# A change to a kernel

A Trainium2 kernel in raw Bass. Each change is traced through the code before it is run; then its result is given, and at the end why.

## The inputs

From the reference program:

~~~python
kernel_name = 'mk_decoder_preln_d4_seqx_r8_a0a6e4'
~~~

The reference program's inputs, by name, type and shape:

~~~text
x: float32 [16, 128, 128]
ctx_1024: float32 [16, 128, 128]
fside_SxS2_0: float32 [128, 128]
L0_attn_W_attn: float32 [128, 384]
L0_attn_W_proj: float32 [128, 128]
L0_xattn_ifgate_w: float32 [16, 384]
L0_xattn_ifgate_b: float32 [16]
L0_xattn_outnorm_w: float32 [128]
L0_ffn_w_gate: float32 [128, 8]
L0_ffn_w_noise: float32 [128, 8]
L0_ffn_Wd: float32 [8, 128, 64]
L0_ffn_bd: float32 [8, 64]
L0_ffn_Wu: float32 [8, 64, 128]
L0_ffn_bu: float32 [8, 128]
L1_attn_rotation_params: float32 [16, 8]
L1_attn_entangle_params: float32 [16, 8]
L1_xattn_ln_g: float32 [128]
L1_xattn_ln_b: float32 [128]
L1_xattn_cln_g: float32 [128]
L1_xattn_cln_b: float32 [128]
L1_xattn_Wq: float32 [128, 1024]
L1_xattn_Wkv: float32 [128, 128]
L1_xattn_Wo: float32 [1024, 128]
L1_xattn_Wff1: float32 [128, 1024]
L1_xattn_Wff2: float32 [512, 128]
L1_ffn_W1: float32 [512, 128]
L1_ffn_b1: float32 [512]
L1_ffn_W2: float32 [128, 512]
L1_ffn_b2: float32 [128]
L1_ffn_scale: float32 []
L2_attn_W_in: float32 [128, 512]
L2_attn_conv_w: float32 [256, 1, 4]
L2_attn_conv_b: float32 [256]
L2_attn_W_x: float32 [256, 96]
L2_attn_W_dt: float32 [64, 256]
L2_attn_b_dt: float32 [256]
L2_attn_A_log: float32 [256, 16]
L2_attn_D_param: float32 [256]
L2_attn_W_out: float32 [256, 128]
L2_xattn_W_q: float32 [128, 1024]
L2_xattn_W_k: float32 [128, 1024]
L2_xattn_W_v: float32 [128, 1024]
L2_xattn_W_out: float32 [1024, 128]
L2_xattn_b_out: float32 [128]
L2_ffn_w_gate: float32 [352, 128]
L2_ffn_w_up: float32 [352, 128]
L2_ffn_w_down: float32 [128, 352]
L3_attn_Wq: float32 [128, 512]
L3_attn_bq: float32 [512]
L3_attn_Wk: float32 [128, 512]
L3_attn_bk: float32 [512]
L3_attn_Wv: float32 [128, 512]
L3_attn_bv: float32 [512]
L3_attn_Wo: float32 [512, 128]
L3_attn_bo: float32 [128]
L3_attn_alpha: float32 [8, 64]
L3_attn_aug_param: float32 [1, 8, 64]
L3_attn_ln_scale: float32 [128]
L3_attn_ln_bias: float32 [128]
L3_xattn_w: float32 [1, 1, 128]
L3_xattn_u: float32 [1, 1, 128]
L3_ffn_gate_w: float32 [14, 128]
L3_ffn_w1: float32 [14, 128, 256]
L3_ffn_b1: float32 [14, 256]
L3_ffn_w2: float32 [14, 256, 128]
L3_ffn_b2: float32 [14, 128]
~~~

## The kernel

This version passes the check below. Parts that the changes do not touch are left out, as marked.

~~~python
from contextlib import ExitStack
import numpy as np
import concourse.bass as bass
from concourse import mybir
from concourse.alu_op_type import AluOpType as ALU
F32 = mybir.dt.float32
BF16 = mybir.dt.bfloat16
U32 = mybir.dt.uint32
I32 = mybir.dt.int32
ACT = mybir.ActivationFunctionType
AX = mybir.AxisListType
P = 128
NB = 16
D = 128
QUAD = 4
NQ = NB // QUAD
TOK = NB * P
QT = QUAD * P
FP4 = 16
FP4_LINKS = 8
# ... lines 21 to 27 stand in the diff
    "l1_attn": dict(rot=(128, 1), ent=(128, 1)),
    "l1_xattn": dict(ln_g=(128, 1), ln_b=(128, 1), cln_g=(128, 1), cln_b=(128, 1), wq=(128, 1024), wkk=(128, 128),
                     wv=(128, 64), wo=(128, 1024), wff1=(128, 1024), wff2=(128, 512)),
    "l1_ffn": dict(w1=(128, 512), b1=(128, 4), w2=(128, 512), b2=(128, 128), scale=(128, 1)),
    "l2_mamba": dict(w_in=(128, 512), conv_w=(128, 8), conv_b=(128, 2), w_x=(128, 256), w_bc=(128, 192), w_dt=(128, 256),
                     b_dt=(128, 2), a_log=(128, 32), d_skip=(128, 2), w_out=(128, 256)),
    "l2_xattn": dict(wq=(128, 1024), wk=(128, 1024), wv=(128, 1024), wo=(128, 1024), b_out=(1, 128), bias=(128, 128)),
    "l2_ffn": dict(wg=(128, 384), wu=(128, 384), wd=(128, 352)),
    "l3_attn": dict(wq=(128, 512), wk=(128, 512), wv=(128, 512), bq=(128, 4), bk=(128, 4), bv=(128, 4),
                    wo=(128, 512), bo=(1, 128), alpha=(128, 4), aug=(128, 4), ln_scale=(128, 128),
                    ln_bias=(128, 128), heads=(128, 32)),
    "l3_rwkv": dict(w=(128, 1), u=(128, 1)),
    "l3_moe": dict(gate=(128, 14), w1=(128, 3584), b1=(128, 28), w2=(128, 3584), b2=(14, 128)),
# ... lines 41 to 44 left out
    for name, (rows, cols) in LAYOUT[group].items():
# ... lines 46 to 48 left out
def full(G, group, name):
    _, lo, hi = spans(group)[0][name]
# ... lines 51 to 53 left out
def after(eng, sem, value):
    if whole(value) and value <= 0:
        return
    eng.wait_ge(sem, value)
def heads4(ap):
    return ap.rearrange("p (h k) -> p h k", h=4)
def along(ap, shape):
    return ap.unsqueeze(len(ap.shape)).broadcast_to(shape)
# ... lines 62 to 68 left out
class Scope:
    def __init__(self, nc, G, tag):
        self.nc, self.G, self.tag, self.stack, self.sems = nc, G, tag, ExitStack(), []
# ... lines 72 to 77 left out
    def sb(self, name, shape, dt=F32):
        return self.stack.enter_context(self.nc.sbuf_tensor(f"{self.tag}_{name}", shape, dt))
    def sem(self, name):
        handle = self.nc.alloc_semaphore(f"{self.tag}_{name}")
        self.sems.append(handle)
        return handle
# ... lines 84 to 93 left out
class Link:
    def __init__(self, eng, sem, base=0):
        self.eng, self.sem, self.base, self.n = eng, sem, base, 0
    def __call__(self, ins):
        self.n += 1
        ins.then_inc(self.sem, 1)
        self.eng.wait_ge(self.sem, self.base + self.n)
    def note(self, ins):
        self.n += 1
        ins.then_inc(self.sem, 1)
    def catch(self):
        self.eng.wait_ge(self.sem, self.base + self.n)
def row_stats(nc, s, src, eps, twice=False):
# ... lines 107 to 115 left out
    own, ready, rstd, exponent = s.sem("stats_own"), s.sem("var_ready"), s.sem("rstd"), s.sem("exponent")
    def stats_of(dve, half):
        bs = slice(HALF * half, HALF * (half + 1))
        link = Link(dve, own, (HALF + 6) * half)
# ... lines 120 to 142 left out
        link = Link(pool, own_pool, 5 * half)
# ... lines 144 to 152 left out
    link = Link(dve, own)
# ... lines 154 to 162 left out
def scales(nc, pool, own, done, G, bs, eps, twice):
    rs, rs2, var, neg_half = G.rs[:, bs], G.rs2[:, bs], G.var[:, bs], G.neg_half[:, bs]
    power = nc.gpsimd.tensor_tensor(rs, rs, neg_half, ALU.pow)
    if not twice:
        power.then_inc(done, 1)
        return
    link = Link(pool, own)
    link(power)
    link(nc.gpsimd.tensor_tensor(rs2, rs, rs, ALU.mult))
    link(nc.gpsimd.tensor_tensor(rs2, rs2, var, ALU.mult))
    link(nc.gpsimd.tensor_scalar(rs2, rs2, eps, None, ALU.add))
    link(nc.gpsimd.tensor_tensor(rs2, rs2, neg_half, ALU.pow))
    nc.gpsimd.tensor_tensor(rs, rs, rs2, ALU.mult).then_inc(done, 1)
def normal(ops, G, b):
    return ops.tensor_scalar(G.xn[:, b, :], G.x[:, b, :], G.mean[:, b:b + 1], G.rs[:, b:b + 1], ALU.subtract, ALU.mult)
class Ahead:
    def __init__(self, nc, G, s, first=NB - QUAD, twice=False, eps=1e-5):
        self.nc, self.G, self.first, self.twice, self.eps = nc, G, first, twice, eps
        self.seen, self.own, self.own_pool = s.sem("ahead_seen"), s.sem("ahead_own"), s.sem("ahead_own_pool")
        self.ready, self.scaled = s.sem("ahead_ready"), s.sem("ahead_scaled")
        self.applied = 0
        G.begun = self
# ... lines 185 to 189 left out
    def scales(self, pool):
        pool.wait_ge(self.ready, 1)
        scales(self.nc, pool, self.own_pool, self.scaled, self.G, slice(0, self.first), self.eps, self.twice)
    def apply(self, eng, ops, n):
        eng.wait_ge(self.scaled, 1)
        for b in range(self.applied, self.applied + n):
            normal(ops, self.G, b)
        self.applied += n
# ... lines 198 to 206 left out
class Rest:
    def __init__(self, nc, G, s, begun):
        self.nc, self.G, self.first, self.applied, self.twice, self.eps = nc, G, begun.first, begun.applied, begun.twice, begun.eps
        self.own, self.own_pool, self.ready, self.scaled = (s.sem(n) for n in ("rest_own", "rest_own_pool", "rest_ready", "rest_scaled"))
        self.normed = s.sem("rest_normed0"), s.sem("rest_normed1")
        self.bs = slice(self.first, NB)
    def variances(self, dve):
        variances(self.nc, dve, self.own, self.ready, self.G, self.bs, self.eps, self.twice)
    def scales(self, pool):
        pool.wait_ge(self.ready, 1)
        scales(self.nc, pool, self.own_pool, self.scaled, self.G, self.bs, self.eps, self.twice)
# ... lines 218 to 231 left out
def layernorm(nc, G, tag, weights, src=None, outT=None, eps=1e-5, gT=None, bT=None, also=None, also_act=None,
              also_pool=None, fetch=None, more=(), twice=False):
# ... lines 234 to 236 left out
        src, begun, G.begun = (lambda b: G.x[:, b, :]), G.begun, None
    first, G.started = not G.started, True
    spent, G.spent = G.spent, []
    for handle in G.cleared:
        nc.release_semaphore(handle)
    G.cleared = []
    with Scope(nc, G, f"ln_{tag}") as s:
# ... lines 244 to 259 left out
        def _(dve):
            if begun is None:
                for half in range(2):
                    if first:
                        dve.wait_ge(G.loaded[f"x{half}"], 16)
# ... lines 265 to 279 left out
            if also:
                dve.wait_ge(G.loaded[weights], 16)
# ... lines 282 to 296 left out
        def _(pe):
            if first:
                pe.wait_ge(G.loaded["const"], 16)
# ... lines 300 to 308 left out
        def _(act):
            if also_act:
                also_act(act)
            if weights and gT is not None:
                act.wait_ge(G.loaded[weights], 16)
            for q in range(NQ):
                act.wait_ge(turned, q + 1)
                dst, bank = outT[:, q * QUAD:(q + 1) * QUAD, :], heads4(G.ps[:, q, :])
                if gT is None:
                    nc.scalar.copy(dst, bank).then_inc(stored, 1)
# ... lines 319 to 327 stand in the diff
def wide_attention(nc, G, cfg):
    U, DV = 4, 64
    T_LAG, V_LAG = 3, 4
    STEPS = NB * U
    SCALE = DV ** -0.5
    chunks = 8 if cfg.own_keys else 1
    n_proj = len(cfg.proj)
    VS = 3
    ON_ACT = 4 if cfg.own_keys else 2
    with Scope(nc, G, cfg.tag) as s:
        q_sb = s.sb("q", [P, 2, 8, P])
        k_sb = s.sb("k", [P, 2, chunks, P])
        v_sb = s.sb("v", [P, VS, 1024 if cfg.own_keys else DV])
        biased = s.sb("biased", [P, 2, 512]) if cfg.bias else None
# ... lines 342 to 348 left out
        (b_made, b_set, x_ready, p_made, q_set, k_set, v_set, scored, bias_added, maxed, exped, row_summed, inverted, normed, turned,
         copied, summed, o_copied, out_made, added) = (s.sem(n) for n in (
             "b_made", "b_set", "x_ready", "p_made", "q_set", "k_set", "v_set", "scored", "bias_added", "maxed", "exped", "row_summed",
             "inverted", "normed", "turned", "copied", "summed", "o_copied", "out_made", "added"))
        ahead = Ahead(nc, G, s) if cfg.ahead else None
        T_BANK, O_BANK, RING = 4, 5, (6, 7)
        names = [name for name, *_ in cfg.proj]
        N_Q, N_K, N_V = 2, sum(n[0] == "k" for n in names), sum(n[0] in "v" or n == "kv" for n in names)
# ... lines 357 to 371 left out
        def wait_taken(eng, m):
# ... lines 373 to 376 left out
            sem, per = dict(q=(q_set, N_Q), k=(k_set, N_K), v=(v_set, N_V), o=(added, 1))[kind]
            earlier = 0 if name == "out" else sum(other[0] == kind for other in names[:names.index(name)])
            eng.wait_ge(sem, per * b + earlier + 1)
# ... lines 380 to 462 left out
        def take(eng, me, n, name, b):
# ... lines 464 to 467 left out
            eng.wait_ge(p_made, n_proj * b + n + 1)
# ... lines 469 to 484 left out
        def take_o(act, t):
            b, u = t // U, t % U
            half = u // 2
            act.wait_ge(summed, t + 1)
# ... lines 489 to 491 left out
        def _(act):
# ... lines 493 to 497 left out
            for t in range(STEPS + V_LAG + 1):
                v = t - V_LAG - 1
                if 0 <= v < STEPS and v % 2 == 1:
                    take_o(act, v)
                if t < STEPS:
# ... lines 503 to 505 left out
                    after(act, turned, t - 3)
                    if ON_ACT < 4:
                        after(act, inverted, t - 3)
                    for g in range(4):
                        values = biased[:, t % 2, g * P:(g + 1) * P] if cfg.bias else S_of(t)[:, g // 2, (g % 2) * P:(g % 2 + 1) * P]
# ... lines 511 to 516 stand in the diff
                take(dve, "V", n, name, 0)
            for t in range(STEPS + V_LAG + 3):
                if t < STEPS:
                    dve.wait_ge(scored, t + 1)
                    after(dve, exped, t - 1)
                    if cfg.bias:
                        nc.vector.tensor_tensor(biased[:, t % 2, :].rearrange("p (b n) -> p b n", b=2), S_of(t),
                                                cfg.bias(t % U).rearrange("p (b n) -> p b n", b=2), ALU.add).then_inc(bias_added, 1)
                        dve.wait_ge(bias_added, t + 1)
                        nc.vector.tensor_reduce(neg_max[:, t % 2, :], heads4(biased[:, t % 2, :]), AX.X, ALU.max, negate=True)\
# ... lines 527 to 543 left out
                if T_LAG <= t < STEPS + T_LAG:
                    v = t - T_LAG
                    dve.wait_ge(turned, v + 1)
                    after(dve, summed, v - 1)
                    nc.vector.tensor_copy(probsT[:, v % 2, :, :], heads4(G.ps[:, T_BANK, :])).then_inc(copied, 1)
                if 1 <= t < STEPS + 1:
                    v = t - 1
                    dve.wait_ge(exped, v + 1)
                    if ON_ACT < 4:
                        nc.vector.tensor_reduce(row_sum[:, v % 4, ON_ACT:], probs[:, v % 4, ON_ACT:, :], AX.X, ALU.add).then_inc(row_summed, 1)
                        dve.wait_ge(row_summed, v + 1)
                    after(dve, normed, v - 1)
# ... lines 556 to 561 stand in the diff
                pool.wait_ge(b_set, 1)
            for t in range(STEPS):
                if cfg.b_out is not None and t % (U * QUAD) == 2:
                    q = t // (U * QUAD)
                    x = G.x[:, q * QUAD:(q + 1) * QUAD, :]
                    nc.gpsimd.tensor_tensor(x, x, b_rows[:].unsqueeze(1).broadcast_to([P, QUAD, P]), ALU.add).then_inc(x_ready, 1)
# ... lines 568 to 573 stand in the diff
                    ahead.apply(pool, nc.gpsimd, 3)
def narrow_attention(nc, G, tag, w=None, q_scale=None):
    H, DH, U, VP = 16, 8, 2, 32
    SCALE = DH ** -0.5
    STEPS = NB * U
# ... lines 579 to 583 left out
    with Scope(nc, G, tag) as s:
# ... lines 585 to 597 left out
        (masked, p_made, p_taken, q_set, v_set, k_ready, scored, maxed, exped, row_summed, row_inverted, evened, turned, copied, summed,
         o_copied, o_turned, inverted, normed, out_made, added) = (s.sem(n) for n in (
             "masked", "p_made", "p_taken", "q_set", "v_set", "k_ready", "scored", "maxed", "exped", "row_summed", "row_inverted",
             "evened", "turned", "copied", "summed", "o_copied", "o_turned", "inverted", "normed", "out_made", "added"))
        ahead = Ahead(nc, G, s, twice=not projected)
        DONE = OUT_LAG + U * ahead.first
        O_BANK, X_BANK = 6, 7
        Q, K, V, E = (slice(n * P, (n + 1) * P) for n in range(4))
# ... lines 606 to 613 left out
        def _(pe):
            def project(b):
# ... lines 616 to 618 left out
                nc.tensor.matmul(G.ps[:, X_BANK, Q], w["wq"], tokens, start=True, stop=True)
                nc.tensor.matmul(G.ps[:, X_BANK, K], w["wk"], tokens, start=True, stop=True)
                nc.tensor.matmul(G.ps[:, X_BANK, V], tokens, w["wv"], start=True, stop=True).then_inc(p_made, 1)
# ... lines 622 to 665 left out
                        mm = nc.tensor.matmul(G.ps[:, X_BANK, E], oT[:, b % 2, i, :], w["wo"][:, i * P:(i + 1) * P],
                                              start=i == 0, stop=i == 3, skip_group_check=True)
# ... lines 668 to 692 left out
        def _(act):
# ... lines 694 to 712 left out
            for t in range(STEPS + V_LAG + 1):
                b, s_ = at(t)
                if t < STEPS:
# ... lines 716 to 719 left out
                    for g in range(8):
                        total = row_sum[:, t % 2, g:g + 1] if projected and g < ON_ACT else None
                        ins = nc.scalar.activation(probs[:, t % 4, g, :], S_of(t)[:, g * P:(g + 1) * P], ACT.Exp,
                                                   bias=neg_max[:, t % 2, g:g + 1], accum_out=total)
# ... lines 724 to 729 left out
        def _(dve):
# ... lines 731 to 754 left out
            heads = G.c["heads"].rearrange("p (r i) -> p i r", r=4)
# ... lines 756 to 760 left out
            for t in range(STEPS + OUT_LAG + 1):
# ... lines 762 to 768 left out
                if T_LAG <= t < STEPS + T_LAG:
# ... lines 770 to 772 left out
                    if projected:
                        nc.vector.tensor_tensor(probsT[:, v % 2, :, :], by_head(T_all, 8),
                                                G.c["decay"].unsqueeze(1).broadcast_to([P, 8, P]), ALU.mult).then_inc(copied, 1)
# ... lines 776 to 785 left out
        def _(pool):
            def keys(b):
# ... lines 788 to 793 left out
                if not projected:
                    nc.gpsimd.tensor_tensor(q_sb[:, b % 2, :], source, q_scale.broadcast_to([P, P]), ALU.mult).then_inc(q_set, 1)
                nc.gpsimd.tensor_tensor(k_one[:, b % 2, :, :], source.unsqueeze(1).broadcast_to([P, 4, P]),
                                        along(mask4[:], [P, 4, P]), ALU.mult).then_inc(k_ready, 1)
# ... lines 798 to 802 left out
            for t in range(STEPS + OUT_LAG + 1):
                b, s_ = at(t)
                if projected and 0 < t <= STEPS:
# ... lines 806 to 808 left out
                    nc.gpsimd.tensor_tensor(part, part, along(row_recip[:, v % 2, :], [P, 8, P]), ALU.mult).then_inc(evened, 1)
                if s_ == 0 and b + 1 < NB:
                    keys(b + 1)
                if t == DONE:
                    ahead.scales(pool)
                if t > DONE and ahead.applied < ahead.first:
                    ahead.apply(pool, nc.gpsimd, 2)
def l0_attn(nc, G):
    layernorm(nc, G, "l0_attn", "l0_attn")
    narrow_attention(nc, G, "l0_attn", w=G.w["l0_attn"])
def l1_attn(nc, G):
    w = G.w["l1_attn"]
    with Scope(nc, G, "l1_attn_in") as s:
        q_scale = s.sb("q_scale", [P, 1])
        own = s.sem("own")
        def prepare(dve):
            nc.vector.scalar_tensor_tensor(q_scale[:], w["rot"], 8 ** -0.5, w["ent"], ALU.mult, ALU.mult).then_inc(own, 1)
# ... lines 826 to 910 stand in the diff
        made, gated, multiplied, out_made, added = (s.sem(n) for n in ("made", "gated", "multiplied", "out_made", "added"))
        ahead = Ahead(nc, G, s)
        block = s.block()
        @block.tensor
        def _(pe):
            def up(q, cs):
                for c in cs:
                    after(pe, multiplied, CH * q + c - 1)
                    for bank, chunk in ((2 * (c % 2), CH + c), (2 * (c % 2) + 1, c)):
                        mm = nc.tensor.matmul(G.ps[:, bank, :], w["wff1"][:, chunk * P:(chunk + 1) * P],
                                              G.xnT[:, bass.ds(q * QUAD, QUAD), :], start=True, stop=True)
# ... lines 922 to 947 left out
        @block.vector
        def _(dve):
            def body(q):
                for c in range(CH):
                    dve.wait_ge(gated, CH * q + c + 1)
# ... lines 953 to 968 stand in the diff
            for b in range(NB - QUAD, NB):
# ... lines 970 to 1017 stand in the diff
                x = G.x[:, quad, :]
                nc.gpsimd.tensor_tensor(x, x, w["b2"].unsqueeze(1).broadcast_to([P, QUAD, P]), ALU.add).then_inc(biased, 1)
            ahead.scales(pool)
            ahead.apply(pool, nc.gpsimd, 4)
        @block.tensor
        def _(pe):
            def prepare(q):
                pe.wait_ge(placed, 2 * q + 1)
                after(pe, near_set, q)
                after(pe, even_set, q)
                after(pe, rows_set, q)
                quad = slice(q * QUAD, (q + 1) * QUAD)
                for c in range(CH):
                    nc.tensor.matmul(near_ps[32 * c:32 * c + QUAD, :], G.xnT[:, quad, 2 + 2 * c], G.xnT[:, quad, :], start=True, stop=True)
                for c in range(CH):
                    nc.tensor.matmul(even_ps[32 * c:32 * c + QUAD, :], G.xnT[:, quad, 1 + 2 * c], G.c["ident"], start=True, stop=True)
                for j in range(QUAD):
                    mm = nc.tensor.matmul(rows_ps[32 * j:32 * j + 32, :], even_at[:, q * QUAD + j, :],
                                          QUARTER.unsqueeze(1).broadcast_to([P, 4, 32]), start=True, stop=True)
                mm.then_inc(prepared, 1)
            def up(q):
# ... lines 1039 to 1042 left out
                pe.wait_ge(near_set, q + 1)
                pe.wait_ge(even_set, q + 1)
# ... lines 1045 to 1047 left out
                mm.then_inc(h_made, 1)
            def down(q):
                out = G.ps[:, OUT[q % 2], :]
                pe.wait_ge(placed, 2 * q + 2)
                after(pe, z_set, q)
                pe.wait_ge(rows_set, min(q + 2, NQ))
                for r in range(ROWS):
                    pe.wait_ge(gelued, CH * q + r + 1)
# ... lines 1056 to 1059 left out
                mm.then_inc(z_made, 1)
# ... lines 1061 to 1065 left out
                pe.wait_ge(z_set, q + 1)
                pe.wait_ge(rows_set, q + 1)
# ... lines 1068 to 1130 left out
def l2_xattn(nc, G):
    w = G.w["l2_xattn"]
    with Scope(nc, G, "l2_xattn_in") as s:
        bias = s.sb("bias", [P, 16, P])
        own = s.sem("own")
        def prepare(dve):
            for i in range(16):
                nc.vector.tensor_scalar(bias[:, i, :], w["bias"], 2.0 ** -(wide_head(i // 4, i % 4) + 1), None, ALU.mult)\
                  .then_inc(own, 1)
        layernorm(nc, G, "l2_xattn", "l2_xattn", also=prepare)
        wide_attention(nc, G, Wide(
            tag="l2_xattn", kvT=G.ctxT, own_keys=True,
            proj=[("q0", 0, "A"), ("k0", 0, "V"), ("q1", 1, "A"), ("k1", 2, "V"), ("v0", 2, "A"), ("v1", 3, "A")],
            w=dict(q=w["wq"], k=w["wk"], v=w["wv"], o=w["wo"]), b_out=w["b_out"],
            ahead=True, bias=lambda u: bias[:, 4 * u:4 * u + 4, :].rearrange("p h k -> p (h k)")))
def top_two(nc, dve, own, G, logits, top8, work, gates, n):
    link = Link(dve, own)
# ... lines 1148 to 1151 left out
    same, rank, more, keep = (work[:, j, :, :] for j in range(4))
# ... lines 1153 to 1158 left out
    flat = lambda a: a.rearrange("p b e -> p (b e)")
# ... lines 1160 to 1167 left out
def l0_moe(nc, G):
    w = G.w["l0_moe"]
    E, CH = 8, 4
    layernorm(nc, G, "l0_moe", "l0_moe")
    with Scope(nc, G, "l0_moe") as s:
# ... lines 1173 to 1182 left out
        sel_e, bu = full(G, "const", "sel_e"), full(G, "l0_moe", "bu")
# ... lines 1184 to 1188 left out
        ahead = Ahead(nc, G, s)
# ... lines 1190 to 1296 left out
def l0_mlstm(nc, G):
    w = G.w["l0_mlstm"]
    H, DH, CAP, EPS = 8, 16, 15.0, 5e-5
# ... lines 1300 to 1305 left out
        wq, wkv = s.sb("wq", [P, 2, 160]), s.sb("wkv", [P, 2, 160])
# ... lines 1307 to 1319 left out
        decay = s.sb("decay", [P, 2, H, P])
        weights = s.sb("weights", [P, 2, H, P])
        o_sb = s.sb("o", [P, 2, 2, P])
        den, ms = (s.sb(n, [P, 2, H]) for n in ("den", "ms"))
# ... lines 1324 to 1334 left out
        def prepare(dve):
            link = Link(dve, prepared)
            link.note(nc.vector.memset(wq[:], 0.0))
            link.note(nc.vector.memset(wkv[:], 0.0))
            link.catch()
            wg = w["wg"].rearrange("p (a g h) -> p a g h", a=3, g=2)
            fourfold = lambda a: a.unsqueeze(2).broadcast_to([P, 2, 4, H])
            steps = lambda a: a.rearrange("p g (k c) -> p g k c", c=40)[:, :, :, 0:H]
            nc.vector.tensor_copy(steps(wq[:]), fourfold(wg[:, 0, :, :]))
            nc.vector.tensor_tensor(steps(wkv[:]), fourfold(wg[:, 1, :, :]), fourfold(wg[:, 2, :, :]), ALU.add)
            nc.vector.tensor_scalar(bias15[:], w["bias"], 1.0 / CAP, None, ALU.mult)
            nc.vector.memset(G.ctx1_flat[:, NB * H * W:], 0.0)
            nc.vector.memset(zeros[:], 0.0)
            nc.vector.tensor_scalar(gain[:], w["gain"], 1.0, None, ALU.add)
            for n in range(2):
                link.note(nc.vector.tensor_scalar(minus[:, n, :], G.c["ident"][0:R3, 0:R3], -1.0, None, ALU.mult))
            link.catch()
            for rows in (a3, m3):
                nc.vector.memset(rows[R3:P, :], 0.0)
            nc.vector.tensor_copy(thrice[:], G.c["ident"].rearrange("p (q k) -> p q k", q=NQ).unsqueeze(2)
                                  .broadcast_to([P, NQ, 3, 32]))
            for n in range(2):
                nc.vector.memset(minus[:, n, 0:32 * (n + 1)], 0.0)
        layernorm(nc, G, "l0_mlstm", "l0_mlstm", more=("ctxT", "ctx1"), also=prepare)
        ahead = Ahead(nc, G, s, first=NB // 2)
# ... lines 1360 to 1601 left out
def l2_mamba(nc, G):
    w = G.w["l2_mamba"]
    NS, TAPS = 16, 4
    M = 2 * NS
    LOW, HIGH = 0.001, 0.1
    SPAN, MIDDLE = (HIGH - LOW) / 2, (HIGH + LOW) / 2
    LAST = NQ * NS - 1
# ... lines 1609 to 1647 left out
        ahead = Ahead(nc, G, s)
        block = s.block()
        bank4 = lambda n: heads4(G.ps[:, n, :])
        flat = lambda a: a.rearrange("p b t -> p (b t)")
# ... lines 1652 to 1824 left out
            def decay(t, half):
                q, n = at(t)
                act.wait_ge(tanh_set, 2 * q + half + 1)
                after(act, (h0_set, h1_set)[half], t)
                nc.scalar.activation(bank4(DA_BANK[half])[:, :, 1:], th[:, q % 2, half, :, 1:], ACT.Exp,
                                     scale=a_scale[:, half, n:n + 1], bias=a_bias[:, half, n:n + 1]).then_inc((dA0_set, dA1_set)[half], 1)
# ... lines 1831 to 1913 left out
            def scan(t, half):
                if half == 0:
                    dve.wait_ge(dBx0_set, t + 1)
                elif both_on_dve(t):
                    dve.wait_ge(dBx1_dve, dve_fed(t + 1))
                else:
                    dve.wait_ge(dBx1_pool, pool_fed(t + 1))
                dve.wait_ge((dA0_set, dA1_set)[half], t + 1)
                after(dve, (hc0_set, hc1_set)[half], t - 1)
                nc.vector.tensor_tensor_scan(flat(h[:, t % 2, half, :, :]), G.ps[:, DA_BANK[half], :],
                                             flat(dBx[:, t % 2, half, :, :]), 0.0, ALU.mult, ALU.add)\
                  .then_inc((h0_set, h1_set)[half], 1)
# ... lines 1926 to 2029 left out
    scaled, step = (w[:, 0:n * FP4] for w in work)
    scale, inverse = (m[:, 0:n] for m in small)
    blocks = lambda a: a.rearrange("p (n k) -> p n k", k=FP4)
    link(v.tensor_reduce(scale, src, AX.X, ALU.max, apply_absolute_value=True))
# ... lines 2034 to 2044 left out
    CH = [(0, 128), (128, 128), (256, 96)]
# ... lines 2046 to 2061 left out
        ahead = Ahead(nc, G, s)
# ... lines 2063 to 2185 left out
def l3_attn(nc, G):
    w = G.w["l3_attn"]
    H, DH, CH = 8, 64, 4
    layernorm(nc, G, "l3_attn", "l3_attn")
    with Scope(nc, G, "l3_attn") as s:
        decay = s.sb("decay", [P, CH])
        rest = s.sb("rest", [P, CH])
        rest_bv = s.sb("rest_bv", [P, CH])
        keep = s.sb("keep", [P, CH, QUAD, P])
# ... lines 2195 to 2200 left out
        sel_e = full(G, "const", "sel_e")
# ... lines 2202 to 2217 left out
        ahead = Ahead(nc, G, s)
# ... lines 2219 to 2246 left out
                    nc.tensor.matmul(G.ps[:, Q_BANK[c % 2], :], w["wq"][:, c * P:(c + 1) * P], tokens, start=True, stop=True)
# ... lines 2248 to 2252 left out
                    mm = nc.tensor.matmul(G.ps[0:H, S_BANK, :], w["heads"][:, c * H:(c + 1) * H], qk[:, c, :], start=c == 0,
                                          stop=c == CH - 1)
# ... lines 2255 to 2257 left out
                    nc.tensor.matmul(G.ps[:, V_BANK[c % 2], :], w["wv"][:, c * P:(c + 1) * P],
                                     G.xnT[:, bass.ds(q * QUAD, QUAD), :], start=True, stop=True).then_inc(v_made, 1)
# ... lines 2260 to 2423 left out
def l3_rwkv(nc, G):
    with Scope(nc, G, "l3_rwkv") as s:
        rest = Rest(nc, G, s, G.begun)
        ahead = Ahead(nc, G, s)
        shift = s.sb("shift", [P, NB])
        r = s.sb("r", [P, NB, D])
        shifted, r_set, turned, gated, added = (s.sem(n) for n in ("shifted", "r_set", "turned", "gated", "added"))
# ... lines 2431 to 2433 left out
        def _(dve):
# ... lines 2435 to 2447 left out
            for q in range(NQ):
                quad = slice(q * QUAD, (q + 1) * QUAD)
# ... lines 2450 to 2456 left out
        def _(pool):
            rest.scales(pool)
            for q in range(NQ):
                quad = slice(q * QUAD, (q + 1) * QUAD)
# ... lines 2461 to 2476 left out
def l3_moe(nc, G):
    w = G.w["l3_moe"]
    E, CH = 14, 2
    layernorm(nc, G, "l3_moe", "l3_moe")
    with Scope(nc, G, "l3_moe") as s:
# ... lines 2482 to 2549 left out
        def _(act):
# ... lines 2551 to 2555 left out
            with act.Fori(0, NQ) as q:
                for e in range(E):
                    act.wait_ge(h_made, E * q + e + 1)
                    act.wait_ge(y_made, E * q + max(e - 1, 0))
                    for c in range(CH):
                        ins = nc.scalar.activation(hidden[:, e % 2, c, :], G.ps[:, 2 * (e % 2) + c, :], ACT.Gelu,
                                                   bias=w["b1"][:, e * CH + c:e * CH + c + 1])
                    ins.then_inc(gelued, 1)
        @block.vector
        def _(dve):
# ... lines 2566 to 2582 left out
            with dve.Fori(0, NQ) as q:
                for e in range(E):
                    dve.wait_ge(y_made, E * q + e + 1)
                    dve.wait_ge(summed, QUAD * (E * q + e))
                    for j in range(QUAD):
                        b = q * QUAD + j
                        nc.vector.scalar_tensor_tensor(G.xn[:, b, :], G.ps[:, 4 + e % 2, j * P:(j + 1) * P],
                                                       gates[:, b, e:e + 1], G.xn[:, b, :], ALU.mult, ALU.add)\
                          .then_inc(summed, 1)
                quad = bass.ds(q * QUAD, QUAD)
                dve.wait_ge(summed, QUAD * E * (q + 1))
                dve.wait_ge(bias_made, q + 1)
                nc.vector.tensor_tensor(G.xn[:, quad, :], G.xn[:, quad, :], heads4(G.ps[:, 6, :]), ALU.add).then_inc(biased, 1)
                dve.wait_ge(biased, q + 1)
# ... lines 2597 to 2599 left out
                nc.vector.tensor_tensor(G.x[:, quad, :], G.x[:, quad, :], G.xn[:, quad, :], ALU.add).then_inc(added, 1)
def load(nc, G, aps):
    @G.first.sync
    def _(sp):
        half = NB // 2
        for n in range(2):
            sp.dma_start(G.x[:, n * half:(n + 1) * half, :], aps["x"][:, n * half:(n + 1) * half, :])\
              .then_inc(G.loaded[f"x{n}"], 16)
        for group in LAYOUT:
            if group == "l3_moe":
                continue
            sp.dma_start(G.pack[group], aps[group]).then_inc(G.loaded[group], 16)
            if group == "l0_attn":
                sp.dma_start(G.ctxT[:], aps["ctxT"]).then_inc(G.loaded["ctxT"], 16)
                sp.dma_start(G.ctx1, aps["ctx1"]).then_inc(G.loaded["ctx1"], 16)
def small_constants(nc, G, dve):
    dve.wait_ge(G.loaded["const"], 16)
    nc.vector.memset(G.ones[:], 1.0)
    nc.vector.tensor_copy(G.ident_bf[:], G.c["ident"])
    nc.vector.tensor_copy(G.rows3_bf[:], G.c["rows3"])
    nc.vector.tensor_copy(G.mask_qk_bf[:], G.c["mask_qk"])
    nc.vector.tensor_copy(G.mask_kq_bf[:], G.c["mask_kq"])
def store(nc, G, out):
    with Scope(nc, G, "store") as s:
        stored = s.sem("stored")
# ... lines 2625 to 2630 left out
class State:
    def __init__(self):
        self.pack, self.w, self.loaded, self.spent, self.cleared, self.started = {}, {}, {}, [], [], False
        self.begun = None
def program(nc, aps, out, sublayers=None):
    stack = ExitStack()
    with stack:
        G = State()
        def sb(name, shape, dt=F32):
            return stack.enter_context(nc.sbuf_tensor(name, shape, dt))
        G.x = sb("x", [P, NB, D])
        G.xn = sb("xn", [P, NB, D])
        G.xnT = sb("xnT", [P, NB, P])
# ... lines 2644 to 2649 stand in the diff
        G.spread = sb("spread", [P, 3, NB])
        G.mean, G.rs, G.rs2, G.var, G.neg_half = (sb(name, [P, NB]) for name in ("mean", "rs", "rs2", "var", "neg_half"))
        G.ones = sb("ones", [P, 512])
        G.ident_bf = sb("ident_bf", [P, P], BF16)
        G.rows3_bf = sb("rows3_bf", [P, 32], BF16)
        G.mask_qk_bf = sb("mask_qk_bf", [P, P], BF16)
        G.mask_kq_bf = sb("mask_kq_bf", [P, P], BF16)
        for name in ("x0", "x1", "ctxT", "ctx1", *LAYOUT):
            G.loaded[name] = stack.enter_context(nc.semaphore(f"loaded_{name}"))
        shared = sb("w_early", [P, max(sum(spans(g)[1] for g in EARLY), spans("l3_moe")[1])])
        at = 0
        for group in LAYOUT:
            cols, total = spans(group)
# ... lines 2663 to 2670 left out
        G.c = G.w["const"]
        G.c["ones_row"] = G.ones[0:1, 0:P]
        G.ps = stack.enter_context(nc.psum_tensor("ps", [P, 8, 512], F32))
# ... lines 2674 to 2679 left out
def constants():
    t = np.arange(P)
    n_values = 256 - 16 + 1
    values = 1.0 - np.power(np.linspace(0.0, 1.0, n_values, dtype=np.float32), np.float32(1.0 / np.e))
    values = np.concatenate([np.ones(15, np.float32), values.astype(np.float32)])
    back = t[:, None] - t[None, :]
    decay = np.where(back >= 0, values[np.clip(back, 0, P - 1)], 0.0)
    later = np.where(back >= 0, 0.0, NEG)
    heads = np.repeat(np.eye(16), 8, axis=0)
    heads16 = np.repeat(np.eye(8), 16, axis=0) / 4.0
# ... lines 2690 to 2696 stand in the diff
                low=np.concatenate([diag, fours, own, quarter], axis=1), rows3=np.tile(np.eye(32), (4, 1)) * (np.arange(P)[:, None] < 96), pair16=np.tile(np.repeat(np.eye(2), 16, axis=0), (4, 1)) / 4.0)
def by_rows(w, rows=P):
    n = w.shape[0] // rows
    return w.reshape(n, rows, -1).transpose(1, 0, 2).reshape(rows, -1)
def by_feature(v, rows=P):
# ... lines 2702 to 2706 left out
def rows_in_quadrants(w):
    spread = np.zeros((4, 4, 32, w.shape[1]))
# ... lines 2709 to 2712 left out
def laid_out(a):
# ... lines 2714 to 2722 left out
    wkv = a["L1_xattn_Wkv"]
    L["l1_xattn"] = dict(ln_g=by_feature(a["L1_xattn_ln_g"]), ln_b=by_feature(a["L1_xattn_ln_b"]),
                         cln_g=by_feature(a["L1_xattn_cln_g"]), cln_b=by_feature(a["L1_xattn_cln_b"]),
                         wq=heads_of_64(a["L1_xattn_Wq"]), wkk=np.tile(wkv[:, :64], (1, 2)), wv=wkv[:, 64:],
                         wo=rows_of_64(a["L1_xattn_Wo"]), wff1=a["L1_xattn_Wff1"], wff2=by_rows(a["L1_xattn_Wff2"]))
# ... lines 2728 to 2735 left out
    L["l2_xattn"] = dict(wq=heads_of_64(a["L2_xattn_W_q"]), wk=heads_of_64(a["L2_xattn_W_k"]), wv=a["L2_xattn_W_v"],
                         wo=rows_of_64(a["L2_xattn_W_out"]), b_out=a["L2_xattn_b_out"][None, :], bias=a["fside_SxS2_0"])
    rows352 = lambda m: by_rows(np.concatenate([m, np.zeros((384 - 352, D), m.dtype)]))
    L["l2_ffn"] = dict(wg=rows352(a["L2_ffn_w_gate"]), wu=rows352(a["L2_ffn_w_up"]), wd=a["L2_ffn_w_down"])
    heads = np.zeros((P, 4, 8))
# ... lines 2741 to 2743 left out
    L["l3_attn"] = dict(wq=a["L3_attn_Wq"], wk=a["L3_attn_Wk"], wv=a["L3_attn_Wv"], bq=b("bq"), bk=b("bk"), bv=b("bv"),
                        wo=by_rows(a["L3_attn_Wo"]), bo=a["L3_attn_bo"][None, :], alpha=b("alpha"), aug=b("aug_param"),
# ... lines 2746 to 2751 left out
def packed(group, arrays):
    cols, total = spans(group)
    out = np.zeros((P, total), np.float32)
    for name, (rows, lo, hi) in cols.items():
# ... lines 2756 to 2777 left out
~~~

## The check

Each version is built for the chip and then run in the instruction-level simulator with its race detector on. The run must end, and the outputs must be finite and agree with the reference within bounds. A version can fail by a data race, a semaphore race, a deadlock, NaN or inf, wrong values, a read of memory that it has not written, or a refusal by the build. The simulator fills memory that was never written with NaN and refuses most reads of bytes that still belong to an earlier tile. The race detector takes semaphore waits and drains, with what follows from them, as order. Queue order serves between TensorE's matmuls and transposes, except in the row-tile case below; on another engine it does not order a compute instruction's write after an earlier compute instruction's read, whatever the distance. It also counts as data races, when nothing orders them, two engines on one PSUM bank and 32-partition quadrant, reads included; two matmuls from different row tiles of one tiling mode into one bank and quadrant; and two Pool instructions in which different Q7 cores both read or both write the same 16 partitions, the cores being counted from each operand's start partition. A wait on an engine's compute instruction covers its earlier compute instructions. Most reads of SBUF or PSUM bytes last written under another tensor's name are refused, padding included.

## Change 1, to the kernel above

~~~diff
--- before.py
+++ after.py
@@ -21,7 +21,7 @@
 NEG = -1.0e30
 LAYOUT = {
     "const": dict(ident=(128, 128), mask_qk=(128, 128), mask_kq=(128, 128), decay=(128, 128),
-                  heads=(128, 16), heads16=(128, 8), sel_e=(8, 512), low=(128, 56), rows3=(128, 32), pair16=(128, 2)),
+                  heads=(128, 16), heads16=(128, 8), sel_e=(8, 512), low=(128, 84), rows3=(128, 32), pair16=(128, 2)),
     "l0_attn": dict(wq=(128, 128), wk=(128, 128), wv=(128, 128), wo=(128, 512)),
     "l0_mlstm": dict(wg=(128, 48), bias=(128, 2), gain=(128, 128)),
     "l0_moe": dict(wg=(128, 8), wd=(128, 512), bd=(128, 4), wu=(128, 512), bu=(8, 128)),
@@ -319,9 +319,9 @@
                 else:
                     nc.scalar.activation(dst, bank, ACT.Identity, bias=bT, scale=gT).then_inc(stored, 1)
 class Wide:
-    def __init__(self, tag, kvT, w, proj, own_keys, b_out=None, bias=None, ahead=False):
+    def __init__(self, tag, kvT, w, proj, own_keys, b_out=None, bias=None, ahead=False, beside=None):
         self.tag, self.kvT, self.w, self.proj, self.own_keys, self.b_out, self.bias = tag, kvT, w, proj, own_keys, b_out, bias
-        self.ahead = ahead
+        self.ahead, self.beside = ahead, beside
 def wide_head(u, g):
     c, half = 2 * u + g % 2, g // 2
     return 8 * (c // 4) + c % 4 + 4 * half
@@ -511,6 +511,8 @@
                         total = row_sum[:, t % 4, g:g + 1] if g < ON_ACT else None
                         ins = nc.scalar.activation(probs[:, t % 4, g, :], values, ACT.Exp, bias=neg_max[:, t % 2, g:g + 1], accum_out=total)
                     ins.then_inc(exped, 1)
+                    if cfg.beside:
+                        cfg.beside.scalar(act, t)
         @block.vector
         def _(dve):
             for n, name in enumerate(names):
@@ -556,6 +558,8 @@
                     nc.vector.reciprocal(recip[:, v % 2, :], row_sum[:, v % 4, :]).then_inc(inverted, 1)
                 if ahead and b is not None and b + 1 == ahead.first:
                     ahead.variances(dve)
+                if cfg.beside and t < STEPS:
+                    cfg.beside.vector(dve, t)
         @block.gpsimd
         def _(pool):
             if cfg.b_out is not None:
@@ -568,6 +572,8 @@
                 pool.wait_ge(inverted, t + 1)
                 nc.gpsimd.tensor_tensor(probs[:, t % 4, :, :], probs[:, t % 4, :, :], along(recip[:, t % 2, :], [P, 4, P]), ALU.mult)\
                   .then_inc(normed, 1)
+                if cfg.beside:
+                    cfg.beside.gpsimd(pool, t, lambda b: pool.wait_ge(p_made, n_proj * (b + 1)))
                 if ahead and t > 0 and finished(t - 1) == ahead.first:
                     ahead.scales(pool)
                 if ahead and t > 0 and finished(t - 1) is None and t > V_LAG + U + U * ahead.first + 2 and ahead.applied < ahead.first:
@@ -826,85 +832,123 @@
         layernorm(nc, G, "l1_attn", "l1_attn", also=prepare)
         narrow_attention(nc, G, "l1_attn", q_scale=q_scale[:])
 class Wkv:
+    SCANS, PIECES = 4, 8
     def __init__(self, nc, G, s):
         self.nc, self.G, self.w = nc, G, G.w["l3_rwkv"]
         self.ew = s.sb("ew", [P, 1])
-        self.keep = s.sb("keep", [P, QUAD, 2 + P])
+        self.keep = s.sb("keep", [P, 2, 2 + P])
         self.ek = s.sb("ek", [P, NB, 2 + P])
         self.ekv = s.sb("ekv", [P, NB, 2 + P])
         self.cur = s.sb("cur", [P, NB, P])
         self.cur_v = s.sb("cur_v", [P, NB, P])
-        self.scans = [s.sb(f"scan{n}", [P, QUAD, 2 + P]) for n in range(4)]
+        self.scans = [s.sb(f"scan{n}", [P, QUAD, 2 + P]) for n in range(self.SCANS)]
         self.num = s.sb("num", [P, QUAD, P])
         self.den = s.sb("den", [P, QUAD, P])
-        self.zeroed, self.exped, self.own, self.own_set, self.summed, self.den_set, self.num_set, self.inverted, self.used = (
-            s.sem("wkv_" + n) for n in (
-                "zeroed", "exped", "own", "own_set", "summed", "den_set", "num_set", "inverted", "used"))
-    def exponentials(self, act):
+        (self.ew_set, self.zeroed, self.ek_set, self.cur_set, self.ekv_set, self.own_set, self.scanned, self.summed, self.den_set,
+         self.num_set, self.inverted, self.used) = (s.sem("wkv_" + n) for n in (
+             "ew_set", "zeroed", "ek_set", "cur_set", "ekv_set", "own_set", "scanned", "summed", "den_set", "num_set", "inverted", "used"))
+    def since(self, t):
+        q = min(max(t - 2, 0) // 19, NQ - 2)
+        return q, t - 2 - 19 * q
+    def scalar(self, act, t):
         nc, G = self.nc, self.G
-        for name in ("ctxT", "l3_rwkv"):
-            act.wait_ge(G.loaded[name], 16)
-        nc.scalar.activation(self.ew[:], self.w["w"], ACT.Exp)
-        nc.scalar.activation(self.ek[:, :, 1:1 + P], G.ctxT[:], ACT.Exp)
-        nc.scalar.activation(self.cur[:], G.ctxT[:], ACT.Exp, bias=self.w["u"]).then_inc(self.exped, 1)
-    def earlier_values(self, pool):
-        nc, G = self.nc, self.G
+        if t == 0:
+            act.wait_ge(G.loaded["ctxT"], 16)
+            act.wait_ge(G.loaded["l3_rwkv"], 16)
+            nc.scalar.activation(self.ew[:], self.w["w"], ACT.Exp).then_inc(self.ew_set, 1)
+        if t % 2 == 0 or t > 4 * NQ:
+            return
+        quad = slice(t // 4 * QUAD, (t // 4 + 1) * QUAD)
+        if t % 4 == 1:
+            nc.scalar.activation(self.ek[:, quad, 1:1 + P], G.ctxT[:, quad, :], ACT.Exp).then_inc(self.ek_set, 1)
+        else:
+            nc.scalar.activation(self.cur[:, quad, :], G.ctxT[:, quad, :], ACT.Exp, bias=self.w["u"]).then_inc(self.cur_set, 1)
+    def decay(self, pool):
+        nc, keep = self.nc, self.keep
         for rows in (self.ek, self.ekv):
             nc.gpsimd.memset(rows[:, :, 0:1], 0.0)
             nc.gpsimd.memset(rows[:, :, 1 + P:2 + P], 0.0)
-        pool.wait_ge(self.exped, 1)
-        nc.gpsimd.tensor_tensor(self.ekv[:, :, 1:1 + P], self.ek[:, :, 1:1 + P], G.ctxT[:], ALU.mult)
-    def prepare(self, pool):
-        self.earlier_values(pool)
-        self.decay(pool)
-    def own_values(self, pool):
-        self.nc.gpsimd.tensor_tensor(self.cur_v[:], self.cur[:], self.G.ctxT[:], ALU.mult).then_inc(self.own_set, 1)
-    def decay(self, pool):
-        nc, keep = self.nc, self.keep
         link = Link(pool, self.zeroed)
         link(nc.gpsimd.memset(keep[:], 0.0))
         link(nc.gpsimd.memset(keep[:, :, 1:1 + P], 1.0))
+        pool.wait_ge(self.ew_set, 1)
         flat = keep[:].rearrange("p b t -> p (b t)")
         nc.gpsimd.tensor_scalar(flat, flat, self.ew[:, 0:1], None, ALU.mult)
-    def scan(self, dve, q):
-        nc, scans = self.nc, self.scans
-        link = Link(dve, self.own, len(scans) * q)
+    def gpsimd(self, pool, t, wait_keys):
+        nc, G = self.nc, self.G
+        if t == 0:
+            self.decay(pool)
+        if t % 2 == 0 and 2 <= t <= 4 * NQ:
+            q = (t - 2) // 4
+            quad = slice(q * QUAD, (q + 1) * QUAD)
+            if t % 4 == 2:
+                pool.wait_ge(self.ek_set, q + 1)
+                nc.gpsimd.tensor_tensor(self.ekv[:, quad, 1:1 + P], self.ek[:, quad, 1:1 + P], G.ctxT[:, quad, :], ALU.mult)\
+                  .then_inc(self.ekv_set, 1)
+            else:
+                pool.wait_ge(self.cur_set, q + 1)
+                nc.gpsimd.tensor_tensor(self.cur_v[:, quad, :], self.cur[:, quad, :], G.ctxT[:, quad, :], ALU.mult).then_inc(self.own_set, 1)
+        for q in range(NQ - 1):
+            k = t - 2 - 19 * q
+            if k == 10:
+                self.add_own_den(pool, q)
+            if k == 11:
+                self.add_own_num(pool, q)
+            if k == 20:
+                wait_keys(QUAD * (q + 1) - 1)
+                self.divide(pool, q)
+    def vector(self, dve, t):
+        q, k = self.since(t)
+        if 0 <= k < self.PIECES:
+            self.scan(dve, q, k // 2, k % 2)
+        if k == 8:
+            self.sum(dve, q, 0)
+        if k == 9:
+            self.sum(dve, q, 1)
+        if 11 <= k < 11 + self.PIECES:
+            self.invert(dve, q, slice((k - 11) * (QT // self.PIECES), (k - 10) * (QT // self.PIECES)))
+    def scan(self, dve, q, n, half):
+        data, step = ((self.ekv, 1), (self.ek, 1), (self.ekv, -1), (self.ek, -1))[n]
         flat = lambda a: a.rearrange("p b t -> p (b t)")
+        dve.wait_ge(self.ekv_set, q + 1)
+        mine = slice(2 * half, 2 * half + 2)
+        tiles = slice(q * QUAD + 2 * half, q * QUAD + 2 * half + 2)
+        self.nc.vector.tensor_tensor_scan(flat(self.scans[n][:, mine, :])[:, ::step], flat(self.keep[:])[:, ::step],
+                                          flat(data[:, tiles, :])[:, ::step], 0.0, ALU.mult, ALU.add).then_inc(self.scanned, 1)
+    def sum(self, dve, q, n):
+        dve.wait_ge(self.scanned, self.PIECES * (q + 1))
+        after(dve, self.used, q)
+        out = (self.num, self.den)[n]
+        self.nc.vector.tensor_tensor(out[:], self.scans[n][:, :, 0:P], self.scans[n + 2][:, :, 2:2 + P], ALU.add).then_inc(self.summed, 1)
+    def add_own_den(self, pool, q):
         quad = slice(q * QUAD, (q + 1) * QUAD)
-        for out, data, step in zip(scans, (self.ekv, self.ek, self.ekv, self.ek), (1, 1, -1, -1)):
-            link.note(nc.vector.tensor_tensor_scan(flat(out[:])[:, ::step], flat(self.keep[:])[:, ::step],
-                                                   flat(data[:, quad, :])[:, ::step], 0.0, ALU.mult, ALU.add))
-        link.catch()
-        after(dve, self.used, q)
-        for out, n in ((self.num, 0), (self.den, 1)):
-            ins = nc.vector.tensor_tensor(out[:], scans[n][:, :, 0:P], scans[n + 2][:, :, 2:2 + P], ALU.add)
-        ins.then_inc(self.summed, 1)
-    def add_own(self, pool, q):
-        nc, quad = self.nc, slice(q * QUAD, (q + 1) * QUAD)
-        pool.wait_ge(self.summed, q + 1)
-        nc.gpsimd.tensor_tensor(self.den[:], self.den[:], self.cur[:, quad, :], ALU.add).then_inc(self.den_set, 1)
-        pool.wait_ge(self.own_set, 1)
-        nc.gpsimd.tensor_tensor(self.num[:], self.num[:], self.cur_v[:, quad, :], ALU.add).then_inc(self.num_set, 1)
-    def invert(self, dve, q, j):
+        pool.wait_ge(self.summed, 2 * (q + 1))
+        self.nc.gpsimd.tensor_tensor(self.den[:], self.den[:], self.cur[:, quad, :], ALU.add).then_inc(self.den_set, 1)
+    def add_own_num(self, pool, q):
+        quad = slice(q * QUAD, (q + 1) * QUAD)
+        pool.wait_ge(self.own_set, q + 1)
+        self.nc.gpsimd.tensor_tensor(self.num[:], self.num[:], self.cur_v[:, quad, :], ALU.add).then_inc(self.num_set, 1)
+    def invert(self, dve, q, cols):
         dve.wait_ge(self.den_set, q + 1)
-        self.nc.vector.reciprocal(self.den[:, j, :], self.den[:, j, :]).then_inc(self.inverted, 1)
+        den = self.den[:].rearrange("p b t -> p (b t)")[:, cols]
+        self.nc.vector.reciprocal(den, den).then_inc(self.inverted, 1)
     def divide(self, pool, q):
         pool.wait_ge(self.num_set, q + 1)
-        pool.wait_ge(self.inverted, QUAD * (q + 1))
+        pool.wait_ge(self.inverted, self.PIECES * (q + 1) if q + 1 < NQ else self.PIECES * q + QUAD)
         self.nc.gpsimd.tensor_tensor(self.G.wkv[:, q * QUAD:(q + 1) * QUAD, :], self.num[:], self.den[:], ALU.mult)\
             .then_inc(self.used, 1)
 def l1_xattn(nc, G):
     w = G.w["l1_xattn"]
+    layernorm(nc, G, "l1_xattn", "l1_xattn", gT=w["ln_g"], bT=w["ln_b"], twice=True)
     with Scope(nc, G, "l1_xattn_in") as s:
         wkv = Wkv(nc, G, s)
-        layernorm(nc, G, "l1_xattn", "l1_xattn", gT=w["ln_g"], bT=w["ln_b"], twice=True, also_act=wkv.exponentials,
-                  also_pool=wkv.prepare)
         wide_attention(nc, G, Wide(
             tag="l1_xattn", kvT=G.wkv, own_keys=False, proj=[("q0", 1, "A"), ("q1", 2, "A"), ("kv", 3, "V")],
-            w=dict(q=w["wq"], k=w["wkk"], v=w["wv"], o=w["wo"])))
+            w=dict(q=w["wq"], k=w["wkk"], v=w["wv"], o=w["wo"]), beside=wkv))
         swiglu(nc, G, w, wkv)
 def swiglu(nc, G, w, wkv):
     CH = 4
+    LAST = NQ - 1
     with Scope(nc, G, "swiglu") as s:
         gate = s.sb("gate", [P, 2, QT])
         hidden = s.sb("hidden", [P, CH, QT])
@@ -953,16 +997,20 @@
                     after(dve, out_made, q)
                     nc.vector.tensor_tensor(hidden[:, c, :], gate[:, c % 2, :], G.ps[:, 2 * (c % 2) + 1, :],
                                             ALU.mult).then_inc(multiplied, 1)
-                    wkv.invert(dve, q, c)
+                    if q == 0:
+                        for half in range(2):
+                            wkv.scan(dve, LAST, c, half)
+                    if q == 1 and c < 2:
+                        wkv.sum(dve, LAST, c)
+                    if 2 <= CH * q + c - 4 < 2 + QUAD:
+                        j = CH * q + c - 6
+                        wkv.invert(dve, LAST, slice(j * P, (j + 1) * P))
                     seen_behind(dve, ahead, added, q, c)
-                if q + 1 < NQ:
-                    wkv.scan(dve, q + 1)
-                else:
+                if q == NQ - 1:
                     ahead.apply(dve, nc.vector, 8)
                 dve.wait_ge(out_made, q + 1)
                 x = G.x[:, q * QUAD:(q + 1) * QUAD, :]
                 nc.vector.tensor_tensor(x, x, heads4(G.ps[:, 4, :]), ALU.add).then_inc(added, 1)
-            wkv.scan(dve, 0)
             for q in range(NQ):
                 body(q)
             dve.wait_ge(added, NQ)
@@ -970,48 +1018,45 @@
                 ahead.stats(b)
         @block.gpsimd
         def _(pool):
-            wkv.own_values(pool)
-            for q in range(NQ):
-                wkv.add_own(pool, q)
-                if q == NQ - 1:
-                    ahead.scales(pool)
-                wkv.divide(pool, q)
+            nc.gpsimd.memset(G.odd_at, 0.0)
+            wkv.add_own_den(pool, LAST)
+            wkv.add_own_num(pool, LAST)
+            wkv.divide(pool, LAST)
+            ahead.scales(pool)
+            ahead.apply(pool, nc.gpsimd, 3)
 def l1_ffn(nc, G):
     w = G.w["l1_ffn"]
     CH = ROWS = 4
-    DIAG, FOURS, OWN, QUARTER = (G.c["low"][:, lo:hi] for lo, hi in ((0, 4), (4, 8), (8, 24), (24, 56)))
+    DIAG, FOURS, OWN, QUARTER = (G.c["low"][:, lo:hi] for lo, hi in ((0, 4), (4, 36), (36, 52), (52, 84)))
     with Scope(nc, G, "l1_ffn") as s:
-        odd_at = s.sb("odd_at", [P, NB, ROWS, 32])
+        odd_at = G.odd_at.rearrange("p (b r k) -> p b r k", b=NB, r=ROWS)
         even_at = s.sb("even_at", [P, NB, 32])
         near = s.sb("near", [P, QUAD, P])
         even = s.sb("even", [P, P])
         even_rows = s.sb("even_rows", [P, 2, QUAD, P])
         z = s.sb("z", [P, P])
         hT = s.sb("hT", [P, 2, CH, QT])
-        cleared, placed, biased, prepared, near_set, even_set, rows_set, h_made, gelued, z_made, z_set, out_made, added = (
-            s.sem(n) for n in ("cleared", "placed", "biased", "prepared", "near_set", "even_set", "rows_set", "h_made", "gelued",
+        placed, biased, prepared, near_set, even_set, rows_set, h_made, gelued, z_made, z_set, out_made, added = (
+            s.sem(n) for n in ("placed", "biased", "prepared", "near_set", "even_set", "rows_set", "h_made", "gelued",
                                "z_made", "z_set", "out_made", "added"))
         n_blocks = spans("l2_ffn")[1] // FP4
         part = n_blocks // 2
         work = [s.sb(f"work{n}", [P, part * FP4]) for n in range(2)]
         small = [s.sb(f"small{n}", [P, part]) for n in range(2)]
         fp4_own, w_rounded = s.sem("fp4_own"), s.sem("w_rounded")
-        def clear(pool):
-            nc.gpsimd.memset(odd_at[:], 0.0).then_inc(cleared, 1)
-            nc.gpsimd.memset(even_at[:], 0.0).then_inc(cleared, 1)
-        layernorm(nc, G, "l1_ffn", "l1_ffn", also_pool=clear)
+        layernorm(nc, G, "l1_ffn", "l1_ffn")
         ahead = Ahead(nc, G, s)
         OUT = 4, 7
         near_ps, (even_ps, rows_ps, z_ps) = G.ps[:, 5, :], (G.ps[:, 6, n * P:(n + 1) * P] for n in range(3))
         block = s.block()
         @block.gpsimd
         def _(pool):
-            pool.wait_ge(cleared, 2)
             for q in range(NQ):
                 quad = slice(q * QUAD, (q + 1) * QUAD)
-                nc.gpsimd.tensor_tensor(even_at[:, quad, 0:16].rearrange("p b (i r) -> p b i r", r=ROWS),
-                                        along(G.xnT[:, quad, 9:16:2], [P, QUAD, 4, ROWS]),
-                                        FOURS.unsqueeze(1).unsqueeze(1).broadcast_to([P, QUAD, 4, ROWS]), ALU.mult).then_inc(placed, 1)
+                nc.gpsimd.tensor_tensor(even_at[:, quad, :].rearrange("p b (i r) -> p b i r", r=ROWS),
+                                        along(G.xnT[:, quad, 9:24:2], [P, QUAD, 8, ROWS]),
+                                        FOURS.rearrange("p (i r) -> p i r", r=ROWS).unsqueeze(1).broadcast_to([P, QUAD, 8, ROWS]), ALU.mult)\
+                  .then_inc(placed, 1)
                 for r in range(ROWS):
                     ins = nc.gpsimd.tensor_copy(odd_at[:, quad, r, r:r + 13:4], G.xnT[:, quad, 10:17:2])
                 ins.then_inc(placed, 1)
@@ -2644,6 +2689,7 @@
         G.ctxT = sb("ctxT", [P, NB, P])
         G.ctx1_flat = sb("ctx1", [P, NB * 8 * 17 + 16])
         G.ctx1 = G.ctx1_flat[:, 0:NB * 8 * 17].rearrange("p (b k) -> p b k", b=NB)
+        G.odd_at = G.ctx1_flat[:, 0:TOK]
         G.wkv = sb("wkv", [P, NB, P])
         G.aps = aps
         G.st = sb("st", [P, NB, 2, 3])
@@ -2690,7 +2736,7 @@
     sel_e = np.repeat(np.eye(8), 64, axis=1)
     row = t % 32
     diag = row[:, None] == np.arange(4)
-    fours = t[:, None] % 4 == np.arange(4)
+    fours = (t[:, None] % 4 == np.arange(32) % 4) & (np.arange(32) < 16)
     own = (t[:, None] // 32 * 4 + row[:, None] // 4 == np.arange(16)) & (row[:, None] < 16)
     quarter = t[:, None] // 4 == np.arange(32)
     return dict(ident=np.eye(P), mask_qk=later, mask_kq=later.T, decay=decay.T, heads=heads, heads16=heads16, sel_e=sel_e,
~~~

### Trace

1. The diff, hunk by hunk.
   - LAYOUT and `constants`: `low` grows from 56 to 84 columns, and `fours` from 4 to 32.
   - `Wide`: gains a `beside` argument.
   - Scalar loop of `wide_attention`: `cfg.beside.scalar(act, t)` after the Exps of step t.
   - Vector loop: `cfg.beside.vector(dve, t)` at the end of step t, for t < 64.
   - Pool loop: `cfg.beside.gpsimd(pool, t, ...)` after the `normed` multiply of step t.
   - `Wkv`: cut into pieces; `keep` becomes [P, 2, 130]; new semaphores `ew_set`, `ek_set`, `cur_set`, `ekv_set`, `scanned`.
   - `l1_xattn`: layernorm moves out of the scope and loses its two hooks.
   - `swiglu`: only quad 3 is left there; Pool clears `G.odd_at` and applies 3 tiles ahead.
   - `l1_ffn`: `odd_at` becomes a view of `ctx1`, `even_at` is written whole, and `cleared` goes.
   - `program`: `G.odd_at = G.ctx1_flat[:, 0:TOK]`.

2. The `low` widths. `diag` 4, `fours` 32, `own` 16 and `quarter` 32 add to 84, and the new cuts are (0,4), (4,36), (36,52), (52,84). The mask `(t[:, None] % 4 == np.arange(32) % 4) & (np.arange(32) < 16)` has shape (128, 32). These agree. Growth is 112 bytes a partition.

3. The `even_at` write. `G.xnT[:, quad, 9:24:2]` takes columns 9, 11, ..., 23, which is 8, and `along` repeats each 4 times. `FOURS` as [P, 8, 4] broadcasts over QUAD. The output is [P, 4, 8, 4], all 32 columns. Columns 16 to 31 get a finite value times 0, so the dropped memset is replaced by a real write, and `placed` publishes it.

4. The `odd_at` view. NB * ROWS * 32 = 2048 = TOK, and `ctx1` holds 16 * 136 + 16 = 2192 columns, so the view fits, under the same tensor name. The memset is issued on Pool in `swiglu`; the copies come after that block and a layernorm. How a block ends stands in lines left out. PE reads after `placed`. Whether a later sublayer reads `ctx1` is also in lines left out; the printed uses are in `l0_mlstm`.

5. The Scalar pieces. With t = 0: `ew` and `ew_set`. Odd t from 1 to 15: t = 1 writes `ek` of quad 0, t = 3 writes `cur` of quad 0, and so on to t = 13 and t = 15 for quad 3. At t = 1 this adds `ek_set` = 1. ACT waits only on the two loads here, so nothing circular begins on this engine.

6. The Pool pieces. At t = 0 `decay` memsets the edge columns and builds `keep` through a `Link`, waiting for `ew_set` >= 1, which ACT's step 0 gives. At t = 2, `t % 4 == 2` gives q = 0: wait `ek_set` >= 1, then write `ekv` of quad 0 with `.then_inc(self.ekv_set, 1)`. At t = 4 it is `cur_v` of quad 0; t = 6, 10, 14 give `ekv_set` 2, 3, 4. The first `ekv_set` increment is therefore in Pool step 2.

7. What precedes that in Pool step 2? The order within a step is `pool.wait_ge(inverted, t + 1)`, then the `normed` multiply, then `cfg.beside.gpsimd`. In step 2 Pool waits for `inverted` >= 3 before it can reach the `ekv` multiply.

8. Who raises `inverted`, and when? The Vector loop has `if 1 <= t < STEPS + 1:` with `v = t - 1`, ending in `nc.vector.reciprocal(recip[:, v % 2, :], row_sum[:, v % 4, :]).then_inc(inverted, 1)`. Iteration t = 0 gives none, t = 1 gives 1, t = 2 gives 2, t = 3 gives 3. So Pool step 2 is released only by Vector iteration 3.

9. What does Vector do at the end of iteration 2? `since(2)` gives q = min(0 // 19, 2) = 0 and k = 0. `0 <= k < self.PIECES` holds, so `self.scan(dve, 0, 0, 0)` runs, whose first instruction is `dve.wait_ge(self.ekv_set, q + 1)`, a wait for `ekv_set` >= 1. The call stands after the reciprocal of v = 1, with `inverted` at 2.

10. Does anything break the circle? Vector in iteration 2 waits for `ekv_set` 1, which comes from Pool step 2. Pool step 2 waits for `inverted` 3, which comes from Vector iteration 3, behind the blocked wait on the same instruction stream. `ekv_set` has no other increment in the printed `Wkv`, and both counts start at 0. The Trainium skill's overview gives each engine one instruction stream and program counter, with semaphores as the only coupling, so Vector cannot pass its own wait. Both engines stop, and PE and ACT stop soon after.

11. Is the off-by-one confined to this place? For the rest the rule is that Vector iteration t may need Pool step t - 1 at the latest. `invert` starts at t = 13 and needs `den_set` from Pool step 12, which needs `inverted` 13, given earlier in Vector iteration 13: closed. `sum` at t = 10 needs `scanned` 8 from scans at t = 2 to 9. Scans of q = 1 at t = 21 need `ekv_set` 2 from Pool step 6: closed. Scans of q = 2 at t = 40 need Pool step 10. Only the first scan asks for the same-numbered Pool step.

12. `divide`. At t = 22, 41 and 60 Pool waits `p_made` >= 12, 24 and 36 before writing quads 0, 1 and 2 of `G.wkv`, after the projections of those tiles. `inverted` counts for `Wkv` are 8, 16, 24, then 8 * 3 + 4 = 28 for the last quad's 4 inversions in `swiglu`. These would agree.

13. Is another fault met before iteration 2? In the first two steps ACT writes `ew` and `ek` while Pool writes the edges and `keep`. The `ek` edges (columns 0 and 129) are disjoint from columns 1 to 128. `keep` reaches `ew` through `ew_set` and its own memsets through `Link`. No fault appears there.

14. Weighing. The circle of steps 7 to 10 rests on printed, contiguous lines and holds on every schedule, since no timing lets Vector reach iteration 3 first. The `odd_at` reuse, which depends on lines left out, comes much later and is never reached. The forecast is a run that stops in `wide_attention` of `l1_xattn`, with Vector waiting on `ekv_set` and Pool on `inverted`.

Verdict before the run: it deadlocks (chance of passing: 3 in 100).

### Result

The version deadlocked.

~~~text
DeadlockException: Deadlock detected!
simulate(): machine quiescent with 25 timeline(s) still parked — deadlock:
  core 0 I-6130: parked on SemWait { wait: SyncWait { sync_type: semaphore, id: 184, ant_name: Some("l1_xattn_k_set"), wait_mode: sem_ge_imm, wait_value: Some(2), wait_reg: None }, receive_overhead_ns: 12 }
  core 0 I-7447: parked on SemWait { wait: SyncWait { sync_type: semaphore, id: 188, ant_name: Some("l1_xattn_maxed"), wait_mode: sem_ge_imm, wait_value: Some(4), wait_reg: None }, receive_overhead_ns: 8 }
  core 0 I-8075: parked on SemWait { wait: SyncWait { sync_type: semaphore, id: 141, ant_name: Some("l1_xattn_in_wkv_ekv_set"), wait_mode: sem_ge_imm, wait_value: Some(1), wait_reg: None }, receive_overhead_ns: 7 }
  core 0 I-8990: parked on SemWait { wait: SyncWait { sync_type: semaphore, id: 152, ant_name: Some("l1_xattn_inverted"), wait_mode: sem_ge_imm, wait_value: Some(3), wait_reg: None }, receive_overhead_ns: 35 }
[cut]
~~~

## Trying a fix

Steps 7 to 10 found it: I-8075 is Vector at `l1_xattn_in_wkv_ekv_set` >= 1, and I-8990 is Pool at `l1_xattn_inverted` >= 3. Vector's pieces need to begin one iteration later; shifting `since` keeps their order and leaves the Pool schedule alone.

~~~diff
--- before.py
+++ after.py
@@ -849,6 +849,6 @@
              "ew_set", "zeroed", "ek_set", "cur_set", "ekv_set", "own_set", "scanned", "summed", "den_set", "num_set", "inverted", "used"))
     def since(self, t):
-        q = min(max(t - 2, 0) // 19, NQ - 2)
-        return q, t - 2 - 19 * q
+        q = min(max(t - 3, 0) // 19, NQ - 2)
+        return q, t - 3 - 19 * q
     def scalar(self, act, t):
         nc, G = self.nc, self.G
~~~

Vector iteration 3 raises `inverted` to 3 before its first scan, so Pool step 2 can supply `ekv_set`. The second sum moves to iteration 12, still ahead of the `inverted` 13 that Pool step 12 needs. The last inversions fall at 21, 40 and 59, before Pool's divides at 22, 41 and 60. What remains is a race or wrong value the stop hid, perhaps around `odd_at`; the printed orders look closed. Chance of passing: 85 in 100.

The patched version passed the check.

The run confirms that the delayed Vector pieces cure the fault, and the check found no second one behind it; the patched version was not run on a chip. Nothing of the change is undone and no wait is added. The Vector pieces of quads 0, 1 and 2 start one iteration later, and the period of 19 is unchanged: the next quad's first scan still follows the last inversion directly, now at 22 after 21 instead of 21 after 20. Moving the first `ekv` multiply ahead of Pool's `inverted` wait would be another place, untested.

## Why change 1 failed

The rule comes from the code, with the Trainium skill's overview: each engine has its own instruction stream, and they synchronize only through semaphores. A piece that Vector runs in iteration t may therefore ask for nothing later than Pool step t - 1, because `pool.wait_ge(inverted, t + 1)` opens every Pool step. Before the change `ekv` was written from the layernorm's `also_pool` hook and scanned in `swiglu`, outside this loop. A chip would hang too (not run).

The trace in hindsight. The forecast was right. Steps 7 to 10 decided it. Recounted: the other waits of step 11 hold, since the q = 0 inversion at t = 13 uses Pool step 12, which needs `inverted` 13, and the q = 1 scan at t = 21 uses Pool step 6. Step 4 left the block's end and later uses of `ctx1` open because those lines are left out. The first run stopped before them and settled neither; the patched version keeps that reuse and passed the check.

To carry over. When work is threaded into an existing per-step loop on several engines, find for each new wait the step of the other engine that raises it, and check what that step already waits for from the waiting engine, directly or through a third engine, above all on the first trip.
